# A change to a kernel

A Trainium2 kernel in Tile for eight cores. Each change is traced through the code before it is run; then its result is given, and at the end why.

## The inputs

The reference program's inputs, by name, type and shape, before any split over the cores:

~~~text
x: bfloat16 [8, 2048, 64]
adj: bfloat16 [2048, 2048]
L0_gnn_H: bfloat16 [2048, 64]
L0_gnn_W: bfloat16 [64, 64]
L0_gnn_W_ind: bfloat16 [64, 64]
L0_gnn_a_node: bfloat16 [64]
L0_gnn_a_gn: bfloat16 [64]
L0_gnn_a_ge: bfloat16 [64]
L0_gnn_fcW: bfloat16 [64, 128]
L0_gnn_fcb: bfloat16 [128]
L0_gnn_av: bfloat16 [128]
L1_gnn_W: bfloat16 [64, 64]
L2_gnn_node_embeddings: bfloat16 [2048, 16]
L2_gnn_weights_pool: bfloat16 [16, 4, 64, 64]
L2_gnn_bias_pool: bfloat16 [16, 64]
L3_gnn_intervention_value: bfloat16 [1, 64]
L3_gnn_W1: bfloat16 [64, 128]
L3_gnn_b1: bfloat16 [64]
L3_gnn_W2: bfloat16 [64, 64]
L3_gnn_b2: bfloat16 [64]
~~~

## The kernel

This version passes the check below. Parts that the changes do not touch are left out, as marked.

~~~python
import concourse.bass as bass
from concourse import mybir
BF = mybir.dt.bfloat16
F32 = mybir.dt.float32
I32 = mybir.dt.int32
ALU = mybir.AluOpType
ACTF = mybir.ActivationFunctionType
AX = mybir.AxisListType.X
G8 = [list(range(8))]
NEG = 1.0e9
EPS = 1e-5
NT = 8
CAP = 512
def input_shard_spec():
    return {}
def exchange(tc, dst, src, pattern, mode="repeat"):
    with tc.collective(replica_groups=G8, shared_outs=[dst], sems=1) as cc:
        (recv,) = cc.sems
        inc = cc.remote_dma_broadcast_einops(dst, src, remote_sem=recv, **{mode: pattern})
        cc.wait_inc(recv, inc, acquire=[dst])
def kernel(tc, ins, outs):
    nc = tc.nc
    V, S_, P_, T = nc.vector, nc.scalar, nc.gpsimd, nc.tensor
    pid = nc.sync.partition_id()
    from contextlib import ExitStack
    with ExitStack() as es:
        cst = es.enter_context(tc.sbuf_pool(name="cst", bufs=1))
        pp = es.enter_context(tc.psum_pool(name="pp", bufs=1))
        midctx = tc.sbuf_pool(name="mid", bufs=1, side="right")
        mid = midctx.__enter__()
        lw = es.enter_context(tc.sbuf_pool(name="lw", bufs=1))
        earlyctx = tc.sbuf_pool(name="early", bufs=1)
        ear = earlyctx.__enter__()
        cur = [mid]
        def e_(shape, dt=BF, name="e"):
            return ear.tile(shape, dt, name=name)
        wk = mid
        def c(shape, dt=BF, name="c"):
            return cur[0].tile(shape, dt, name=name)
        def k_(shape, dt=BF, name="k"):
            return cst.tile(shape, dt, name=name)
        def big(shape=[128, 512], dt=F32):
            return pp.tile(shape, dt, tag="big", bufs=4, name="big")
        def acc(shape=[128, 512], dt=F32):
            return pp.tile(shape, dt, tag="acc", bufs=2, name="acc")
        def sm(shape, dt=F32):
            return pp.tile(shape, dt, tag="sm", bufs=2, name="sm")
# ... lines 48 to 50 left out
        idf = k_([128, 128], F32, name="idf")
        V.memset(idf[:], 1.0)
        P_.affine_select(out=idf[:], in_=idf[:], compare_op=ALU.is_equal, fill=0.0, base=0,
                         pattern=[[-1, 128]], channel_multiplier=1)
        idb = k_([128, 128], name="idb")
        V.tensor_copy(out=idb[:], in_=idf[:])
        onesb = k_([128, 128], name="onesb")
        V.memset(onesb[:], 1.0)
        ub = c([128, 128], name="ub")
# ... lines 60 to 66 stand in the diff
        onesf = c([64, 128], F32, name="onesf")
        V.memset(onesf[:], 1.0)
        x = ins["x"]
        H = ins["L0_gnn_H"]
        emb = ins["L2_gnn_node_embeddings"]
        ld = nc.sync.dma_start
        hn = e_([128, 16, 64], name="hn")
        ld(out=hn[:], in_=H[:, :].rearrange("(p k) e -> p k e", k=16))
        w0 = c([64, 64], name="w0")
        S_.dma_start(out=w0[:], in_=ins["L0_gnn_W"][:, :])
        a3 = c([64, 3], name="a3")
        for i, k in enumerate(("L0_gnn_a_node", "L0_gnn_a_gn", "L0_gnn_a_ge")):
            S_.dma_start(out=a3[:, i:i + 1], in_=ins[k][:].rearrange("(p o) -> p o", o=1))
        xbe = e_([128, 16, 64], name="xbe")
        ld(out=xbe[:].rearrange("p k f -> p (k f)").unsqueeze(1),
# ... lines 82 to 84 left out
        fcb = c([128, 1], name="fcb")
        ld(out=fcb[:], in_=ins["L0_gnn_fcb"][:].rearrange("(p o) -> p o", o=1))
        av = c([128, 1], name="av")
        ld(out=av[:], in_=ins["L0_gnn_av"][:].rearrange("(p o) -> p o", o=1))
        adjl = ear.tile([128, 2, 2048], BF, tag="adjl", name="adjl")
        ld(out=adjl[:].rearrange("p t m -> p (t m)").unsqueeze(1),
           in_=ins["adj"][:, :].rearrange("(p r t) m -> p r (t m)", r=8, t=2)[:, bass.ds(pid, 1), :])
        hl = c([128, 2, 64], name="hl")
        ld(out=hl[:].rearrange("p t e -> p (t e)").unsqueeze(1),
           in_=H[:, :].rearrange("(p r t) e -> p r (t e)", r=8, t=2)[:, bass.ds(pid, 1), :])
        xl = c([128, 2, 8, 64], name="xl")
# ... lines 96 to 98 left out
        embn = k_([128, 16, 16], name="embn")
        ld(out=embn[:], in_=emb[:, :].rearrange("(p k) d -> p k d", k=16))
        embl = c([128, 2, 16], name="embl")
# ... lines 102 to 122 left out
        bpool = k_([16, 64], name="bpool")
# ... lines 124 to 128 left out
        def evac(i, out, in_):
            if i % 2:
                S_.copy(out=out, in_=in_)
            else:
                V.tensor_copy(out=out, in_=in_)
        def bdiag(src, name):
            o = c([128, 128], name=name)
            V.memset(o[:], 0.0)
            V.tensor_copy(out=o[0:64, 0:64], in_=src)
            V.tensor_copy(out=o[64:128, 64:128], in_=src)
            return o
        wext = c([65, 66], name="wext")
# ... lines 141 to 145 left out
        wad = c([128, 6], name="wad")
        V.memset(wad[:], 0.0)
        capt = e_([128, 16, 64], F32, name="capt")
        V.tensor_scalar(out=capt[:], in0=hn[:], scalar1=0.0, scalar2=3.0e38, op0=ALU.is_gt, op1=ALU.mult)
        ps = sm([64, 64], BF)
        T.transpose(out=ps[:], in_=w0[:], identity=idb[0:64, 0:64])
        wt2 = c([64, 2, 64], name="wt2")
        V.tensor_copy(out=wt2[:], in_=ps[:].unsqueeze(1).to_broadcast([64, 2, 64]))
        ps = sm([128, 3])
        T.matmul(ps[:], lhsT=wt2[:].rearrange("p a f -> p (a f)"), rhs=a3[:], start=True, stop=True)
        wa = c([128, 3], F32, name="wa")
        V.tensor_copy(out=wa[:], in_=ps[:])
        V.tensor_copy(out=wad[0:64, 0:1], in_=wa[0:64, 0:1])
        V.tensor_copy(out=wad[64:128, 1:2], in_=wa[64:128, 0:1])
        V.tensor_tensor(out=wad[0:64, 2:3], in0=wa[0:64, 0:1], in1=wad[0:64, 0:1], op=ALU.subtract)
        V.tensor_tensor(out=wad[64:128, 3:4], in0=wa[64:128, 0:1], in1=wad[64:128, 1:2], op=ALU.subtract)
        V.tensor_copy(out=wad[0:64, 4:5], in_=wa[0:64, 1:2])
        V.tensor_copy(out=wad[64:128, 5:6], in_=wa[64:128, 1:2])
        xT2 = e_([128, 8, 128], name="xT2")
        ps = big([128, 8, 128], BF)
        for j in range(8):
            T.transpose(out=ps[:, j, :], in_=xbe[:, 2 * j:2 * j + 2, :].rearrange("p k f -> p (k f)"), identity=idb[:])
        V.tensor_copy(out=xT2[:, 0:4], in_=ps[:, 0:4])
        S_.copy(out=xT2[:, 4:8], in_=ps[:, 4:8])
        ps = sm([128, 16])
        for j in range(8):
            for g in range(2):
                T.matmul(ps[:, 2 * j:2 * j + 2], lhsT=xT2[:, j, :], rhs=wad[:, 2 * g:2 * g + 2], start=(g == 0), stop=(g == 1))
        sraw = c([128, 16], F32, name="sraw")
# ... lines 175 to 180 stand in the diff
        mx = c([128, 64], F32, name="mx")
        V.tensor_reduce(out=mx[:], in_=L[:].rearrange("p k e -> p e k"), axis=AX, op=ALU.max)
        adjTl = lw.tile([128, 16, 256], BF, tag="adjTl", name="adjTl")
        adjT = k_([128, 8, 16, 256], name="adjT")
        def adj_tr(h):
            ps = big([128, 2, 256], BF)
            for k2 in range(2):
                k = h * 2 + k2
                for t in range(2):
                    T.transpose(out=ps[:, k2, t * 128:t * 128 + 128], in_=adjl[:, t, k::16], identity=idb[:])
            S_.copy(out=adjTl[:, h * 2:h * 2 + 2, :], in_=ps[:])
        ps = sm([64, 128])
        T.transpose(out=ps[:], in_=mx[:], identity=idf[:])
        m64 = c([64, 1], F32, name="m64")
        V.tensor_reduce(out=m64[:], in_=ps[:], axis=AX, op=ALU.max)
        md = c([64, 64], F32, name="md")
# ... lines 197 to 219 stand in the diff
        V.tensor_reduce(out=cnt[:], in_=h01l[:], axis=AX, op=ALU.add)
        zz = c([128, 2], F32, name="zz")
        V.tensor_scalar(out=zz[:], in0=cnt[:], scalar1=0.0, scalar2=None, op0=ALU.is_equal)
        nz = c([128, 2], BF, name="nz")
        V.tensor_scalar(out=nz[:], in0=cnt[:], scalar1=0.0, scalar2=None, op0=ALU.is_gt)
        heff = e_([128, 2, 64], F32, name="heff")
        V.tensor_tensor(out=heff[:], in0=h01l[:], in1=zz[:].unsqueeze(2).to_broadcast([128, 2, 64]), op=ALU.max)
        V.scalar_tensor_tensor(out=cnt[:], in0=zz[:], scalar=64.0, in1=cnt[:], op0=ALU.mult, op1=ALU.add)
        cntb = c([128, 2], name="cntb")
# ... lines 229 to 244 stand in the diff
        V.tensor_scalar(out=aggf[:], in0=ps[:, 0:64], scalar1=rden[:], scalar2=None, op0=ALU.mult)
        ex = c([64, 64], F32, name="ex")
        S_.activation(out=ex[:], in_=aggf[:], func=ACTF.Exp)
        V.tensor_scalar(out=payf[0:64, 32:33], in0=ps[:, 65:66], scalar1=rden[:], scalar2=None, op0=ALU.mult)
        V.tensor_copy(out=pay[0:64, 0:64], in_=aggf[:])
# ... lines 250 to 257 stand in the diff
                for k in range(16):
                    for h in range(2):
                        T.matmul(ps[h * 64:h * 64 + 64, :], lhsT=xs[:, 2 * j + h, k, :], rhs=adjTl[:, k, :],
                                 start=(k == 0), stop=(k == 15))
                    if k % 4 == 3:
                        if k == 15:
                            S_.copy(out=xiT[:, j, :], in_=ps[:])
                        yield
        indg = ind_chunks()
        def fill(n=1):
            for _ in range(n):
                next(indg, None)
        for h in range(4, 8):
# ... lines 271 to 276 stand in the diff
        T.matmul(ps[:], lhsT=fcw2[0:64, :], rhs=heT[:], start=True, stop=True)
        incl = e_([128, 2, 64], F32, name="incl")
        for t in range(2):
            V.tensor_tensor_scan(out=incl[:, t, :], data0=onesb[:, 0:64], data1=heff[:, t, :], initial=base[:, t:t + 1],
                                 op0=ALU.mult, op1=ALU.add)
        iq = e_([128, 2, 64], I32, name="iq")
        V.tensor_scalar(out=iq[:], in0=incl[:], scalar1=-1.0, scalar2=None, op0=ALU.add)
# ... lines 284 to 294 stand in the diff
                T.matmul(ps[:, t:t + 1], lhsT=adjTl[:, k, t * 128:t * 128 + 128], rhs=onesb[:, 0:1],
                         start=(k == 0), stop=(k == 15))
        V.tensor_copy(out=payf[:, 34:36], in_=ps[:])
        rdeg = c([128, 2], F32, name="rdeg")
        V.tensor_scalar(out=rdeg[:], in0=payf[:, 34:36], scalar1=1.0, scalar2=None, op0=ALU.max)
        V.reciprocal(out=rdeg[:], in_=rdeg[:])
        aggf32 = k_([128, 8, 36], F32, name="aggA")
        with tc.collective(replica_groups=G8, shared_outs=[aggf32[:], adjT[:]], sems=5) as cc:
            def adjq(q):
                dst = adjT[:, :, q * 4:q * 4 + 4, :].rearrange("p r k c -> p r (k c)")
                inc = cc.remote_dma_broadcast_einops(
                    dst, adjTl[:, q * 4:q * 4 + 4, :].rearrange("p k c -> p (k c)"), remote_sem=cc.sems[q],
                    repeat="R p f -> S p R f")
                cc.wait_inc(cc.sems[q], inc, acquire=[dst])
            inc = cc.remote_dma_broadcast_einops(aggf32[:], payf[:], remote_sem=cc.sems[4], repeat="R p f -> S p R f")
            cc.wait_inc(cc.sems[4], inc, acquire=[aggf32[:]])
# ... lines 311 to 350 stand in the diff
        ps = big([128, NT, 128], BF)
        for j in range(NT):
            T.transpose(out=ps[:, j, :], in_=OE[:, j, :], identity=idb[:])
        V.tensor_copy(out=OET[:], in_=ps[:])
        S_.mul(out=OEN[:], in_=ps[:], mul=-1.0)
        nzp = c([128, NT], F32, name="nzp")
        ps = sm([128, NT])
        for j in range(NT):
# ... lines 359 to 364 stand in the diff
        lgl = c([128, 2, 8], name="lgl")
        V.tensor_tensor(out=lgl[:], in0=aggf32[:, :, 32:34].rearrange("p b i -> p i b"), in1=lgh[:], op=ALU.subtract)
        agb, seh, agl, sel = lgh[:, 0, :], lgh[:, 1, :], lgl[:, 0, :], lgl[:, 1, :]
        ps = sm([128, NT, 8])
        for j in range(NT):
            T.matmul(ps[:, j, :], lhsT=SS[:, j, :], rhs=hgl[:, j // 4, :], start=True, stop=False)
            T.matmul(ps[:, j, :], lhsT=OET[:, j, :], rhs=agb, start=False, stop=False)
            T.matmul(ps[:, j, :], lhsT=OET[:, j, :], rhs=agl, start=False, stop=True)
# ... lines 373 to 403 stand in the diff
        zps, uus = {}, {}
        def pd(j):
            dp = big([128, 8, 64])
            T.matmul(dp[:], lhsT=SS[:, j, :], rhs=hloc[:, j // 4, :], start=True, stop=False)
            T.matmul(dp[:], lhsT=OEN[:, j, :], rhs=agr, start=False, stop=True)
            zps[j] = wk.tile([128, 8, 64], BF, tag="zp", bufs=2, name="zp")
            V.tensor_tensor(out=zps[j][:], in0=dp[:], in1=bc(beta, j), op=ALU.mult)
        def pz(j):
            ap_ = big([128, 8, 64])
            T.matmul(ap_[:], lhsT=OET[:, j, :], rhs=agr, start=True, stop=False)
            T.matmul(ap_[:], lhsT=idb[:], rhs=zps[j][:], start=False, stop=True)
            ee = wk.tile([128, 8, 64], BF, tag="ee", bufs=2, name="ee")
            S_.activation(out=ee[:], in_=ap_[:], func=ACTF.Exp)
            rr = wk.tile([128, 8, 64], BF, tag="rr", bufs=2, name="rr")
            S_.activation(out=rr[:], in_=ap_[:], func=ACTF.Relu)
            zps[j] = ee, rr
        def pq(j):
            ee, rr = zps[j]
            qq = wk.tile([128, 8, 64], BF, tag="qq", bufs=2, name="qq")
            V.scalar_tensor_tensor(out=qq[:], in0=ee[:], scalar=1.0, in1=rr[:], op0=ALU.min, op1=ALU.add)
            uu = wk.tile([128, 8, 64], BF, tag="uu", bufs=3, name="uu")
            V.scalar_tensor_tensor(out=uu[:], in0=qq[:], scalar=-1.0, in1=bc(wgt, j), op0=ALU.add, op1=ALU.mult)
            uus[j] = uu
        def pn(j):
            t = j // 4
            T.matmul(num[t][:], lhsT=ST[:, j, :], rhs=uus[j][:], start=(j % 4 == 0), stop=(j % 4 == 3))
            if j % 4 == 3:
                V.tensor_tensor(out=gg[:, t, :].rearrange("p (b f) -> p b f", b=8), in0=num[t][:],
                                in1=rdn[:, t, :].unsqueeze(2).to_broadcast([128, 8, 64]), op=ALU.mult)
        wibd = bdiag(wi[:], "wibd")
        fcz = c([128, 2, 128], name="fcz")
        V.memset(fcz[:], 0.0)
        V.tensor_copy(out=fcz[0:64, 0], in_=fcw2[0:64, :])
        V.tensor_copy(out=fcz[64:128, 1], in_=fcw2[0:64, :])
        scs = c([128, 2, 2, 8], F32, name="scs")
        mean = c([128, 2], name="mean")
# ... lines 440 to 461 stand in the diff
        xlc = xl
        v4 = lambda a: a[:].rearrange("p t (b f) -> p t b f", b=8)
        bc8 = lambda a: a.unsqueeze(2).to_broadcast([128, 8, 64])
        xm = c([128, 2, 8], F32, name="xm")
        im = c([128, 2, 8], F32, name="im")
        gm = c([128, 2, 8], F32, name="gm")
        def x_mean():
            ps = sm([128, 2, 8])
            for t in range(2):
                for j in range(4):
                    T.matmul(ps[:, t, 2 * j:2 * j + 2], lhsT=xlT[:, j, t * 128:t * 128 + 128], rhs=mean[:], start=True, stop=True)
            V.tensor_copy(out=xm[:], in_=ps[:])
            for t in range(2):
                P_.tensor_tensor(out=xlc[:, t], in0=xl[:, t], in1=bc8(xm[:, t, :]), op=ALU.subtract)
        def industry(t):
            ps = big()
            for j in range(4):
# ... lines 479 to 492 stand in the diff
            P_.tensor_tensor(out=xlc[:, t], in0=xlc[:, t], in1=ggc[:, t], op=ALU.add)
            V.tensor_tensor(out=cc_[:, t, :], in0=scs[:, 0, t, :], in1=psc[:, 0, :], op=ALU.subtract)
            S_.activation(out=cc_[:, t, :], in_=cc_[:, t, :], func=ACTF.Tanh, scale=0.5)
            V.tensor_scalar(out=cc_[:, t, :], in0=cc_[:, t, :], scalar1=0.5, scalar2=0.5, op0=ALU.mult, op1=ALU.add)
# ... lines 497 to 503 stand in the diff
            for i in range(4):
                T.transpose(out=ps[:, i * 128:i * 128 + 128], in_=embn[:, q * 4 + i, :], identity=idb[:])
            evac(q, embT[:, q * 512:q * 512 + 512], ps[:])
        elT = c([16, 256], name="elT")
        ps = sm([16, 256], BF)
        for t in range(2):
            T.transpose(out=ps[:, t * 128:t * 128 + 128], in_=embl[:, t, :], identity=idb[:])
        V.tensor_copy(out=elT[:], in_=ps[:])
        aptTl = lw.tile([128, 16, 256], BF, tag="adjTl", name="aptTl")
        apl = ear.tile([128, 2, 2048], BF, tag="adjl", name="apl")
        ast = {}
        def apt_mm(t):
            m4 = c([128, 4], F32, name="m4_%d" % t)
            gps = [acc(), acc(), big(), big()]
            for q in range(4):
                T.matmul(gps[q][:], lhsT=elT[:, t * 128:t * 128 + 128], rhs=embT[:, q * 512:q * 512 + 512], start=True, stop=True)
                V.tensor_reduce(out=m4[:, q:q + 1], in_=gps[q][:], axis=AX, op=ALU.max)
            nm = c([128, 1], F32, name="nm%d" % t)
            V.tensor_reduce(out=nm[:], in_=m4[:], axis=AX, op=ALU.max)
            V.tensor_scalar(out=nm[:], in0=nm[:], scalar1=0.0, scalar2=-1.0, op0=ALU.max, op1=ALU.mult)
            ast[t] = gps, nm
        def apt_exp(t):
            gps, nm = ast[t]
            enm = c([128, 1], F32, name="enm%d" % t)
            S_.activation(out=enm[:], in_=nm[:], func=ACTF.Exp)
            ep = ear.tile([128, 4, 512], BF, tag="ep", name="ep")
            for q in range(4):
                S_.activation(out=ep[:, q, :], in_=gps[q][:], func=ACTF.Exp, bias=nm[:])
            ast[t] = ep, enm
        def apt_nrm(t):
            ep, enm = ast[t]
            ssum = c([128, 1], F32, name="ssum%d" % t)
            V.tensor_scalar(out=ep[:], in0=ep[:], scalar1=enm[:], scalar2=0.0, op0=ALU.max, op1=ALU.add,
                            accum_out=ssum[:])
            rs = c([128, 1], F32, name="rs%d" % t)
            V.reciprocal(out=rs[:], in_=ssum[:])
            V.tensor_scalar(out=apl[:, t, :], in0=ep[:].rearrange("p q c -> p (q c)"), scalar1=rs[:], scalar2=None, op0=ALU.mult)
        def apt_tr(h):
            ps = big([128, 2, 256], BF)
            for k2 in range(2):
                k = h * 2 + k2
# ... lines 545 to 583 stand in the diff
        V.tensor_scalar(out=onec[:], in0=cc_[:, 1, 0:1], scalar1=0.0, scalar2=1.0, op0=ALU.mult, op1=ALU.add)
        epst = k_([128, 1], F32, name="epst")
        V.tensor_scalar(out=epst[:], in0=onec[:], scalar1=EPS, scalar2=None, op0=ALU.mult)
        x1l = mid.tile([128, 8, 2, 64], BF, tag="hloc", name="x1l")
        for t in range(2):
            norm(nc, wk, epst, dds[t], x1l[:, :, t, :], 8)
        x1 = k_([128, 16, 64], name="x1")
        with tc.collective(replica_groups=G8, shared_outs=[x1[:]], sems=1, stream="x1") as cc:
            dst = x1[:].rearrange("p (r t) f -> p r (t f)", t=2)
            inc = cc.remote_dma_broadcast_einops(dst, x1l[:].rearrange("p b t f -> p b (t f)"), remote_sem=cc.sems[0],
                                                 rearrange="R p S f -> S p R f")
            cc.wait_inc(cc.sems[0], inc, acquire=[dst])
# ... lines 596 to 598 left out
        def tr64(src, name, dup=True):
            ps = sm([64, 64], BF)
            T.transpose(out=ps[:], in_=src, identity=idb[0:64, 0:64])
            o = k_([128 if dup else 64, 64], name=name)
# ... lines 603 to 606 left out
        def center(ap, shape, name, out):
            m = k_(shape[:-1], F32, name=name)
            V.tensor_reduce(out=m[:], in_=ap, axis=AX, op=ALU.add)
            V.tensor_scalar(out=m[:], in0=m[:], scalar1=-1.0 / 64, scalar2=None, op0=ALU.mult)
            P_.tensor_tensor(out=out, in0=ap, in1=m[:].unsqueeze(len(shape) - 1).to_broadcast(shape), op=ALU.add)
# ... lines 612 to 615 left out
        V.tensor_copy(out=degA[:], in_=aggf32[:, :, 34:36])
        dinv = k_([128, 16], F32, name="dinv")
        S_.activation(out=dinv[:], in_=degA[:].rearrange("p r t -> p (r t)"), func=ACTF.Sqrt, bias=onec[:])
        V.reciprocal(out=dinv[:], in_=dinv[:])
        embf = k_([128, 16, 16], F32, name="embf")
        V.tensor_copy(out=embf[:], in_=embn[:])
        def tapp(ps, lhs, ch, k0, k1, last=True):
# ... lines 623 to 640 left out
        y1 = k_([128, 16, 64], name="y1")
        for ch in range(4):
            V.tensor_tensor(out=y1[:, 4 * ch:4 * ch + 4, :], in0=x1[:, 4 * ch:4 * ch + 4, :],
                            in1=dinv[:, 4 * ch:4 * ch + 4].unsqueeze(2).to_broadcast([128, 4, 64]), op=ALU.mult)
        a12 = k_([128, 16, 2, 64], name="a12")
        apx = k_([128, 16, 2, 64], name="apx")
        y1k = lambda k: y1[:, k, :]
        def app1(ch):
            ps = big()
            tapp(ps, y1k, ch, 0, 16, False)
            for i in range(4):
                h = i % 2
                T.matmul(ps[h * 64:h * 64 + 64, i * 128:i * 128 + 128], lhsT=y1k(4 * ch + i), rhs=idb[:],
                         start=False, stop=(i >= 2))
            return tev(ps)
        def post1(ch, uT):
            ps = acc([128, 4, 64])
            for i in range(4):
                pmm(ps, i, uT, i * 128, w1c[:], True, True)
            z = lw.tile([128, 4, 64], F32, tag="z", bufs=2, name="z")
            cs = slice(4 * ch, 4 * ch + 4)
# ... lines 662 to 667 stand in the diff
        u[1] = app1(1)
        post1(0, u[0])
        for h in range(4):
            apt_tr(h)
        u[2] = app1(2)
# ... lines 673 to 678 stand in the diff
        weT = tr64(w31[:, 64:128], "weT")
        w2T = tr64(w32[:], "w2T", False)
        w2c = k_([64, 64], name="w2c")
# ... lines 682 to 689 stand in the diff
        m2T = k_([128, 64], name="m2T")
        V.tensor_copy(out=m2T[0:64, :], in_=ps[:, 0:64])
        V.tensor_copy(out=m2T[64:128, :], in_=ps[:, 0:64])
        m1T = k_([64, 64], name="m1T")
        V.tensor_copy(out=m1T[:], in_=ps[:, 64:128])
        ps = sm([1, 128])
        T.matmul(ps[:, 0:64], lhsT=b2col[:], rhs=weT[0:64, :], start=True, stop=True)
        T.matmul(ps[:, 64:128], lhsT=b2col[:], rhs=wvT[:], start=True, stop=True)
        wrow = k_([1, 128], F32, name="wrow")
        V.tensor_copy(out=wrow[:], in_=ps[:])
        V.tensor_tensor(out=wrow[:, 64:128], in0=wrow[:, 64:128], in1=b1row[:], op=ALU.add)
        rst = k_([128, 3, 64], name="rst")
        V.memset(rst[:], 0.0)
        V.tensor_copy(out=rst[0:64, 0], in_=wvT[:])
        V.tensor_copy(out=rst[96:97, 0], in_=b1row[:])
        V.tensor_copy(out=rst[0:64, 1], in_=m1T[:])
        V.tensor_copy(out=rst[64:65, 1], in_=wrow[:, 0:64])
        V.tensor_copy(out=rst[96:97, 1], in_=wrow[:, 64:128])
        V.tensor_copy(out=rst[0:64, 2], in_=w2c[:])
        V.tensor_copy(out=rst[96:97, 2], in_=b2c[:])
        ps = sm([16, 128])
        T.transpose(out=ps[:], in_=degA[:].rearrange("p r t -> p (r t)"), identity=idf[:])
        degT = k_([16, 128], name="degT")
        V.tensor_copy(out=degT[:], in_=ps[:])
        degd = nc.dram_tensor("degd", [16, 128], BF)
        nc.sync.dma_start(out=degd[:, :], in_=degT[:])
        V.tensor_tensor(out=praw[64:128, 1], in0=praw[64:128, 1], in1=praw[64:128, 0], op=ALU.subtract)
# ... lines 717 to 748 stand in the diff
        def ev(i, out, in_):
            if i % 2:
                S_.copy(out=out, in_=in_)
            else:
                V.tensor_copy(out=out, in_=in_)
        pa1 = [big([128, 4, 64]) for _ in range(4)]
# ... lines 755 to 764 left out
        for ch in range(4):
            P_.tensor_tensor(out=xb2[:, 4 * ch:4 * ch + 4, :], in0=apx[:, 4 * ch:4 * ch + 4, 1, :],
                             in1=eb[:, 4 * ch:4 * ch + 4, :], op=ALU.add)
        pkA = c([128, 2048], name="pkA")
        pkB = c([128, 2048], name="pkB")
        def pack(dst, src, ch):
            ps = sm([128, 512], BF)
            for i in range(4):
                T.transpose(out=ps[:, i * 128:i * 128 + 128], in_=src[:, 4 * ch + i].rearrange("p a f -> p (a f)"), identity=idb[:])
            ev(ch + 1, dst[:, ch * 512:ch * 512 + 512], ps[:])
# ... lines 775 to 832 left out
        V.tensor_copy(out=v0[:], in_=x3[:, 0, :])
        V.tensor_copy(out=v0[0:1, :], in_=iv[:])
        vk = lambda k: v0[:] if k == 0 else x3[:, k, :]
        outS = aptp.tile([128, 8, 16, 64], BF, tag="aptT", name="outS")
# ... lines 837 to 845 left out
        def post3(s, ch, uT, hN):
            src, dst = hTs[s % 2], hTs[(s + 1) % 2]
# ... lines 848 to 865 left out
        def fin(ch):
# ... lines 867 to 872 left out
            dst = outS[:, :, 4 * ch:4 * ch + 4, :].rearrange("p b k f -> p b (k f)")
            inc = co.remote_dma_broadcast_einops(dst, xo[:, 4 * ch:4 * ch + 4, :].rearrange("p k f -> p (k f)"),
                                                 remote_sem=co.sems[ch], repeat="R p f -> S p R f")
            co.wait_inc(co.sems[ch], inc, acquire=[dst])
# ... lines 877 to 881 left out
        before = [lambda: ds(14), lambda: ds(15)]
        cctx = None
        for s in range(3):
            hN = wk.tile([128, 16, 64], BF, tag="hN", bufs=2, name="hN") if s < 2 else None
            if s == 2:
                cctx = tc.collective(replica_groups=G8, shared_outs=[outS[:]], sems=4, stream="out")
# ... lines 888 to 935 left out
def norm(nc, wk, epst, z, out, n, mul=None):
# ... lines 937 to 941 left out
    nc.vector.reciprocal(out=v[:], in_=v[:])
    (mul or nc.vector).tensor_tensor(out=out, in0=z[:], in1=v[:].unsqueeze(2).to_broadcast([128, n, 64]), op=ALU.mult)
~~~

## The check

Each version is built for the chip and then run in the instruction-level simulator with its race detector on. The run must end, and the outputs must be finite and agree with the reference within bounds. A version can fail by a data race, a semaphore race, a deadlock, NaN or inf, wrong values, a read of memory that it has not written, or a refusal by the build. The simulator fills memory that was never written with NaN and refuses most reads of bytes that still belong to an earlier tile. Tile gives a tile its slot at its first write; tiles of one tag take their slots in the order in which the code first writes them, while other ready work may be reordered; a deadlock over slots is found when the kernel is built.

## Change 1, to the kernel above

~~~diff
--- before.py
+++ after.py
@@ -60,7 +60,7 @@
         V.memset(ub[:], 1.0)
         P_.affine_select(out=ub[:], in_=ub[:], compare_op=ALU.is_gt, fill=0.0, base=0,
                          pattern=[[1, 128]], channel_multiplier=-1)
-        iof = e_([128, CAP], F32, name="iof")
+        iof = ear.tile([128, CAP], F32, tag="ep", name="iof")
         P_.iota(iof[:], pattern=[[1, CAP]], base=0, channel_multiplier=0, allow_small_or_imprecise_dtypes=True)
         pid1 = c([128, 1], F32, name="pid1")
         P_.iota(pid1[:], pattern=[[1, 1]], base=1, channel_multiplier=1, allow_small_or_imprecise_dtypes=True)
@@ -175,6 +175,7 @@
         V.tensor_copy(out=sraw[:], in_=ps[:])
         sA = c([128, 16], F32, name="sA")
         V.scalar_tensor_tensor(out=sA[:], in0=sraw[:], scalar=0.2, in1=sraw[:], op0=ALU.mult, op1=ALU.max)
+        wbd = bdiag(w0[:], "wbd")
         L = capt
         V.scalar_tensor_tensor(out=L[:], in0=capt[:], scalar=-NEG, in1=sA[:].unsqueeze(2).to_broadcast([128, 16, 64]),
                                op0=ALU.add, op1=ALU.min)
@@ -197,23 +198,6 @@
         V.tensor_scalar(out=md[:], in0=idf[0:64, 0:64], scalar1=m64[:], scalar2=None, op0=ALU.mult)
         psm = sm([128, 64])
         T.matmul(psm[:], lhsT=onesf[:], rhs=md[:], start=True, stop=True)
-        adj_tr(0)
-        adj_tr(1)
-        V.tensor_copy(out=wext[0:64, 0:64], in_=w0[:])
-        V.tensor_copy(out=wext[0:64, 65:66], in_=wa[0:64, 2:3])
-        pA = e_([128, 16, 64], name="pA")
-        for q in range(2):
-            qs = slice(8 * q, 8 * q + 8)
-            V.tensor_tensor(out=L[:, qs], in0=L[:, qs], in1=psm[:].unsqueeze(1).to_broadcast([128, 8, 64]), op=ALU.subtract)
-            S_.activation(out=pA[:, qs], in_=L[:, qs], func=ACTF.Exp)
-        adj_tr(2)
-        adj_tr(3)
-        psA = sm([128, 64])
-        for k in range(16):
-            T.matmul(psA[0:64, :], lhsT=xbe[:, k, :], rhs=pA[:, k, :], start=(k == 0), stop=(k == 15))
-            T.matmul(psA[64:128, :], lhsT=onesb[:, 0:64], rhs=pA[:, k, :], start=(k == 0), stop=(k == 15))
-        fcbf = c([128, 1], F32, name="fcbf")
-        V.tensor_copy(out=fcbf[:], in_=fcb[:])
         h01l = e_([128, 2, 64], F32, name="h01l")
         V.tensor_scalar(out=h01l[:], in0=hl[:], scalar1=0.0, scalar2=None, op0=ALU.is_gt)
         cnt = c([128, 2], F32, name="cnt")
@@ -229,16 +213,47 @@
         V.tensor_copy(out=cntb[:], in_=cnt[:])
         nbl = c([128, 2, 64], name="nbl")
         V.tensor_scalar(out=nbl[:], in0=heff[:], scalar1=-1.0, scalar2=NEG, op0=ALU.add, op1=ALU.mult)
-        ps = sm([128, 2])
-        T.matmul(ps[:], lhsT=ub[:], rhs=cntb[:], start=True, stop=True)
+        psb = sm([128, 2])
+        T.matmul(psb[:], lhsT=ub[:], rhs=cntb[:], start=True, stop=True)
+        adj_tr(0)
+        adj_tr(1)
+        V.tensor_copy(out=wext[0:64, 0:64], in_=w0[:])
+        V.tensor_copy(out=wext[0:64, 65:66], in_=wa[0:64, 2:3])
+        pA = e_([128, 16, 64], name="pA")
+        for q in range(2):
+            qs = slice(8 * q, 8 * q + 8)
+            V.tensor_tensor(out=L[:, qs], in0=L[:, qs], in1=psm[:].unsqueeze(1).to_broadcast([128, 8, 64]), op=ALU.subtract)
+            S_.activation(out=pA[:, qs], in_=L[:, qs], func=ACTF.Exp)
         base = c([128, 2], F32, name="base")
-        V.tensor_copy(out=base[:], in_=ps[:])
+        V.tensor_copy(out=base[:], in_=psb[:])
         end = c([128, 2], F32, name="end")
         V.tensor_tensor(out=end[:], in0=base[:], in1=cnt[:], op=ALU.add)
+        SS = c([128, NT, 128], name="SS")
+        for t in range(2):
+            t2 = ear.tile([128, CAP], BF, tag="t2", name="t2")
+            V.tensor_scalar(out=t2[:], in0=iof[:], scalar1=end[:, t:t + 1], scalar2=None, op0=ALU.is_ge)
+            V.scalar_tensor_tensor(out=SS[:, t * 4:t * 4 + 4, :].rearrange("p j s -> p (j s)"), in0=iof[:],
+                                   scalar=base[:, t:t + 1], in1=t2[:], op0=ALU.is_ge, op1=ALU.subtract)
+        adj_tr(2)
+        adj_tr(3)
+        psA = sm([128, 64])
+        for k in range(16):
+            T.matmul(psA[0:64, :], lhsT=xbe[:, k, :], rhs=pA[:, k, :], start=(k == 0), stop=(k == 15))
+            T.matmul(psA[64:128, :], lhsT=onesb[:, 0:64], rhs=pA[:, k, :], start=(k == 0), stop=(k == 15))
+        fcbf = c([128, 1], F32, name="fcbf")
+        V.tensor_copy(out=fcbf[:], in_=fcb[:])
+        xlT = c([128, 4, 256], name="xlT")
+        xiT = c([128, 4, 256], name="xiT")
         axT = c([65, 64], name="axT")
         V.tensor_copy(out=axT[:], in_=psA[0:65, :])
         ps = sm([64, 66])
         T.matmul(ps[:], lhsT=axT[:], rhs=wext[:], start=True, stop=True)
+        psx = big([128, 4, 256], BF)
+        for j in range(4):
+            for t in range(2):
+                T.transpose(out=psx[:, j, t * 128:t * 128 + 128], in_=xl[:, t, 2 * j:2 * j + 2, :], identity=idb[:])
+        for hh in range(2):
+            evac(hh, xlT[:, 2 * hh:2 * hh + 2], psx[:, 2 * hh:2 * hh + 2])
         rden = c([64, 1], F32, name="rden")
         V.reciprocal(out=rden[:], in_=ps[:, 64:65])
         aggf = c([64, 64], F32, name="aggf")
@@ -250,8 +265,6 @@
         V.tensor_scalar(out=ex[:], in0=ex[:], scalar1=1.0, scalar2=-1.0, op0=ALU.min, op1=ALU.add)
         he = c([64, 64], name="he")
         V.scalar_tensor_tensor(out=he[:], in0=aggf[:], scalar=0.0, in1=ex[:], op0=ALU.max, op1=ALU.add)
-        xlT = c([128, 4, 256], name="xlT")
-        xiT = c([128, 4, 256], name="xiT")
         def ind_chunks():
             for j in range(4):
                 ps = big([128, 256])
@@ -271,6 +284,16 @@
             adj_tr(h)
         ps = sm([64, 64], BF)
         T.transpose(out=ps[:], in_=he[:], identity=idb[0:64, 0:64])
+        hloc = mid.tile([128, 2, 512], BF, tag="hloc", name="hloc")
+        hgl = c([128, 2, 8], name="hgl")
+        psg = sm([128, 2, 8])
+        for t in range(2):
+            psh = big()
+            for j in range(4):
+                T.matmul(psh[:, j * 128:j * 128 + 128], lhsT=xlT[:, j, t * 128:t * 128 + 128], rhs=wbd[:], start=True, stop=True)
+                T.matmul(psg[:, t, 2 * j:2 * j + 2], lhsT=xlT[:, j, t * 128:t * 128 + 128], rhs=wad[:, 4:6], start=True, stop=True)
+            S_.copy(out=hloc[:, t, :], in_=psh[:])
+        V.tensor_copy(out=hgl[:], in_=psg[:])
         heT = c([64, 64], name="heT")
         V.tensor_copy(out=heT[:], in_=ps[:])
         ps = sm([128, 64])
@@ -284,11 +307,22 @@
         V.tensor_scalar(out=iq[:], in0=iq[:], scalar1=127, scalar2=None, op0=ALU.bitwise_and)
         qm = c([128, 2, 64], name="qm")
         V.scalar_tensor_tensor(out=qm[:], in0=iq[:], scalar=1.0, in1=heff[:], op0=ALU.add, op1=ALU.mult)
+        ST = c([128, NT, 128], name="ST")
+        pst = big([128, NT, 128], BF)
+        for j in range(NT):
+            T.transpose(out=pst[:, j, :], in_=SS[:, j, :], identity=idb[:])
+        S_.copy(out=ST[:], in_=pst[:])
         thA = c([128, 64], name="thA")
         S_.activation(out=thA[:], in_=ps[:], func=ACTF.Tanh, bias=fcbf[:])
         ps = sm([64, 1])
         T.matmul(ps[:], lhsT=thA[:], rhs=av[:], start=True, stop=True)
         V.tensor_copy(out=payf[0:64, 33:34], in_=ps[:])
+        pso = sm([128, NT, 64])
+        for j in range(NT):
+            T.matmul(pso[:, j, :], lhsT=SS[:, j, :], rhs=qm[:, j // 4, :], start=True, stop=True)
+        OE = mid.tile([128, NT, 128], BF, tag="OE", name="OE")
+        P_.memset(OE[:, :, 64:128], 0.0)
+        V.tensor_scalar(out=OE[:, :, 0:64], in0=pso[:], scalar1=pid1[:], scalar2=None, op0=ALU.is_equal)
         ps = sm([128, 2])
         for t in range(2):
             for k in range(16):
@@ -311,40 +345,6 @@
             for q in range(4):
                 adjq(q)
         aggA = aggf32[:].rearrange("p b f -> p (b f)").bitcast(BF).rearrange("p (b f) -> p b f", b=8)
-        SS = c([128, NT, 128], name="SS")
-        for t in range(2):
-            t2 = ear.tile([128, CAP], BF, tag="t2", name="t2")
-            V.tensor_scalar(out=t2[:], in0=iof[:], scalar1=end[:, t:t + 1], scalar2=None, op0=ALU.is_ge)
-            V.scalar_tensor_tensor(out=SS[:, t * 4:t * 4 + 4, :].rearrange("p j s -> p (j s)"), in0=iof[:],
-                                   scalar=base[:, t:t + 1], in1=t2[:], op0=ALU.is_ge, op1=ALU.subtract)
-        ps = big([128, 4, 256], BF)
-        for j in range(4):
-            for t in range(2):
-                T.transpose(out=ps[:, j, t * 128:t * 128 + 128], in_=xl[:, t, 2 * j:2 * j + 2, :], identity=idb[:])
-        for hh in range(2):
-            evac(hh, xlT[:, 2 * hh:2 * hh + 2], ps[:, 2 * hh:2 * hh + 2])
-        wbd = bdiag(w0[:], "wbd")
-        ST = c([128, NT, 128], name="ST")
-        ps = big([128, NT, 128], BF)
-        for j in range(NT):
-            T.transpose(out=ps[:, j, :], in_=SS[:, j, :], identity=idb[:])
-        S_.copy(out=ST[:], in_=ps[:])
-        ps = sm([128, NT, 64])
-        for j in range(NT):
-            T.matmul(ps[:, j, :], lhsT=SS[:, j, :], rhs=qm[:, j // 4, :], start=True, stop=True)
-        OE = mid.tile([128, NT, 128], BF, tag="OE", name="OE")
-        P_.memset(OE[:, :, 64:128], 0.0)
-        V.tensor_scalar(out=OE[:, :, 0:64], in0=ps[:], scalar1=pid1[:], scalar2=None, op0=ALU.is_equal)
-        hloc = mid.tile([128, 2, 512], BF, tag="hloc", name="hloc")
-        hgl = c([128, 2, 8], name="hgl")
-        psg = sm([128, 2, 8])
-        for t in range(2):
-            ps = big()
-            for j in range(4):
-                T.matmul(ps[:, j * 128:j * 128 + 128], lhsT=xlT[:, j, t * 128:t * 128 + 128], rhs=wbd[:], start=True, stop=True)
-                T.matmul(psg[:, t, 2 * j:2 * j + 2], lhsT=xlT[:, j, t * 128:t * 128 + 128], rhs=wad[:, 4:6], start=True, stop=True)
-            S_.copy(out=hloc[:, t, :], in_=ps[:])
-        V.tensor_copy(out=hgl[:], in_=psg[:])
         fill(2)
         OET = c([128, NT, 128], name="OET")
         OEN = c([128, NT, 128], name="OEN")
@@ -359,6 +359,17 @@
             T.matmul(ps[:, j:j + 1], lhsT=SS[:, j, :], rhs=nz[:, j // 4:j // 4 + 1], start=True, stop=True)
         V.tensor_copy(out=nzp[:], in_=ps[:])
         fill(4)
+        embT = e_([16, 2048], name="embT")
+        for q in range(4):
+            ps = big([16, 512], BF)
+            for i in range(4):
+                T.transpose(out=ps[:, i * 128:i * 128 + 128], in_=embn[:, q * 4 + i, :], identity=idb[:])
+            evac(q, embT[:, q * 512:q * 512 + 512], ps[:])
+        elT = c([16, 256], name="elT")
+        ps = sm([16, 256], BF)
+        for t in range(2):
+            T.transpose(out=ps[:, t * 128:t * 128 + 128], in_=embl[:, t, :], identity=idb[:])
+        V.tensor_copy(out=elT[:], in_=ps[:])
         agr = aggA[:, :, 0:64]
         lgh = c([128, 2, 8], name="lgh")
         V.tensor_copy(out=lgh[:], in_=aggf32[:, :, 32:34].rearrange("p b i -> p i b"))
@@ -373,31 +384,6 @@
         beta = c([128, NT, 8], F32, name="beta")
         S_.activation(out=beta[:], in_=ps[:], func=ACTF.Tanh, scale=0.5)
         V.tensor_scalar(out=beta[:], in0=beta[:], scalar1=0.5, scalar2=0.5, op0=ALU.mult, op1=ALU.add)
-        sd = c([128, 8, 64], name="sd")
-        V.tensor_tensor(out=sd[:], in0=idb[:, 0:64].unsqueeze(1).to_broadcast([128, 8, 64]),
-                        in1=seh.unsqueeze(2).to_broadcast([128, 8, 64]), op=ALU.mult)
-        mng = c([128, 2, 8], name="mng")
-        for t in range(2):
-            ps = big([128, 8, 64])
-            T.matmul(ps[:], lhsT=onesb[:], rhs=sd[:], start=True, stop=False)
-            T.matmul(ps[:], lhsT=idb[:], rhs=nbl[:, t, :].unsqueeze(1).to_broadcast([128, 8, 64]), start=False, stop=True)
-            V.tensor_reduce(out=mng[:, t, :], in_=ps[:], axis=AX, op=ALU.max, negate=True)
-        wgt = c([128, NT, 8], F32, name="wgt")
-        wgb = c([128, NT, 8], name="wgb")
-        ps = sm([128, NT, 8])
-        for j in range(NT):
-            T.matmul(ps[:, j, :], lhsT=SS[:, j, :], rhs=mng[:, j // 4, :], start=True, stop=False)
-            T.matmul(ps[:, j, :], lhsT=OET[:, j, :], rhs=seh, start=False, stop=False)
-            T.matmul(ps[:, j, :], lhsT=OET[:, j, :], rhs=sel, start=False, stop=True)
-        V.tensor_tensor(out=wgt[:], in0=ps[:], in1=nzp[:].unsqueeze(2).to_broadcast([128, NT, 8]), op=ALU.mult)
-        S_.activation(out=wgt[:], in_=wgt[:], func=ACTF.Exp)
-        V.tensor_copy(out=wgb[:], in_=wgt[:])
-        psd = sm([128, 2, 8])
-        for t in range(2):
-            for j in range(4):
-                T.matmul(psd[:, t, :], lhsT=ST[:, 4 * t + j, :], rhs=wgb[:, 4 * t + j, :], start=(j == 0), stop=(j == 3))
-        rdn = c([128, 2, 8], F32, name="rdn")
-        V.reciprocal(out=rdn[:], in_=psd[:])
         num = [acc([128, 8, 64]) for _ in range(2)]
         gg = c([128, 2, 512], name="gg")
         bc = lambda a, j: a[:, j, :].unsqueeze(2).to_broadcast([128, 8, 64])
@@ -440,22 +426,26 @@
         V.memset(mean[:], 0.0)
         V.memset(mean[0:64, 0:1], 1.0 / 64)
         V.memset(mean[64:128, 1:2], 1.0 / 64)
-        def scores(si, src, t):
-            ps = big([128, 4, 128], BF)
+        def scores(src, t):
+            ps = sm([128, 4, 128], BF)
             for j in range(4):
                 T.transpose(out=ps[:, j, :], in_=src[:, t, j * 128:j * 128 + 128], identity=idb[:])
             TT = wk.tile([128, 4, 128], BF, tag="TT", bufs=2, name="TT")
             S_.copy(out=TT[:], in_=ps[:])
+            yield
+            ths = []
+            for h in range(2):
+                pss = sm([128, 512])
+                T.matmul(pss[:], lhsT=fcz[:, h, :], rhs=TT[:], start=True, stop=True)
+                th = wk.tile([128, 4, 128], BF, tag="th", bufs=4, name="th")
+                S_.activation(out=th[:], in_=pss[:].rearrange("p (a b) -> p a b", a=4), func=ACTF.Tanh, bias=fcbf[:])
+                ths.append(th)
+            yield
             psc = sm([128, 2, 8])
             for j in range(4):
                 T.matmul(psc[:, 1, 2 * j:2 * j + 2], lhsT=TT[:, j, :], rhs=mean[:], start=True, stop=True)
-            for h in range(2):
-                pss = big()
-                T.matmul(pss[:], lhsT=fcz[:, h, :], rhs=TT[:], start=True, stop=True)
-                th = wk.tile([128, 4, 128], BF, tag="th", bufs=2, name="th")
-                S_.activation(out=th[:], in_=pss[:].rearrange("p (a b) -> p a b", a=4), func=ACTF.Tanh, bias=fcbf[:])
-                for j in range(4):
-                    T.matmul(psc[:, 0, 2 * j + h:2 * j + h + 1], lhsT=th[:, j, :], rhs=av[:], start=True, stop=True)
+                for h in range(2):
+                    T.matmul(psc[:, 0, 2 * j + h:2 * j + h + 1], lhsT=ths[h][:, j, :], rhs=av[:], start=True, stop=True)
             return psc
         ind = c([128, 2, 512], name="ind")
         indc = c([128, 2, 8, 64], name="indc")
@@ -479,14 +469,15 @@
                 T.matmul(ps[:, j * 128:j * 128 + 128], lhsT=xiT[:, j, t * 128:t * 128 + 128], rhs=wibd[:], start=True, stop=True)
             S_.mul(out=ind[:, t, :], in_=ps[:], mul=rdeg[:, t:t + 1])
         def ind_scores(t):
-            psc = scores(0, ind, t)
+            psc = yield from scores(ind, t)
             V.tensor_copy(out=scs[:, 0, t, :], in_=psc[:, 0, :])
             V.tensor_copy(out=im[:, t, :], in_=psc[:, 1, :])
             P_.tensor_tensor(out=indc[:, t], in0=v4(ind)[:, t], in1=bc8(im[:, t, :]), op=ALU.subtract)
         ggc = mid.tile([128, 2, 8, 64], BF, tag="OE", name="ggc")
         cc_ = c([128, 2, 8], F32, name="cc_")
+        dds = {}
         def gg_scores(t):
-            psc = scores(1, gg, t)
+            psc = yield from scores(gg, t)
             V.tensor_copy(out=gm[:, t, :], in_=psc[:, 1, :])
             V.tensor_tensor(out=ggc[:, t], in0=v4(gg)[:, t], in1=bc8(gm[:, t, :]), op=ALU.subtract)
             V.tensor_tensor(out=indc[:, t], in0=indc[:, t], in1=ggc[:, t], op=ALU.subtract)
@@ -497,7 +488,7 @@
             dd = wk.tile([128, 8, 64], F32, tag="dd", bufs=2, name="dd")
             V.tensor_tensor(out=dd[:], in0=indc[:, t], in1=bc8(cc_[:, t, :]), op=ALU.mult)
             V.tensor_tensor(out=dd[:], in0=dd[:], in1=xlc[:, t], op=ALU.add)
-            return dd
+            dds[t] = dd
         embT = e_([16, 2048], name="embT")
         for q in range(4):
             ps = big([16, 512], BF)
@@ -545,39 +536,59 @@
                 for t in range(2):
                     T.transpose(out=ps[:, k2, t * 128:t * 128 + 128], in_=apl[:, t, k * 128:k * 128 + 128], identity=idb[:])
             evac(h, aptTl[:, h * 2:h * 2 + 2, :], ps[:])
+        sd = c([128, 8, 64], name="sd")
+        V.tensor_tensor(out=sd[:], in0=idb[:, 0:64].unsqueeze(1).to_broadcast([128, 8, 64]),
+                        in1=seh.unsqueeze(2).to_broadcast([128, 8, 64]), op=ALU.mult)
         pd(0)
         pd(1)
+        mng = c([128, 2, 8], name="mng")
+        for t in range(2):
+            ps = big([128, 8, 64])
+            T.matmul(ps[:], lhsT=onesb[:], rhs=sd[:], start=True, stop=False)
+            T.matmul(ps[:], lhsT=idb[:], rhs=nbl[:, t, :].unsqueeze(1).to_broadcast([128, 8, 64]), start=False, stop=True)
+            V.tensor_reduce(out=mng[:, t, :], in_=ps[:], axis=AX, op=ALU.max, negate=True)
+        fill(4)
+        pz(0)
+        wgt = c([128, NT, 8], F32, name="wgt")
+        wgb = c([128, NT, 8], name="wgb")
+        ps = sm([128, NT, 8])
+        for j in range(NT):
+            T.matmul(ps[:, j, :], lhsT=SS[:, j, :], rhs=mng[:, j // 4, :], start=True, stop=False)
+            T.matmul(ps[:, j, :], lhsT=OET[:, j, :], rhs=seh, start=False, stop=False)
+            T.matmul(ps[:, j, :], lhsT=OET[:, j, :], rhs=sel, start=False, stop=True)
+        V.tensor_tensor(out=wgt[:], in0=ps[:], in1=nzp[:].unsqueeze(2).to_broadcast([128, NT, 8]), op=ALU.mult)
+        S_.activation(out=wgt[:], in_=wgt[:], func=ACTF.Exp)
+        V.tensor_copy(out=wgb[:], in_=wgt[:])
+        psd = sm([128, 2, 8])
+        for t in range(2):
+            for j in range(4):
+                T.matmul(psd[:, t, :], lhsT=ST[:, 4 * t + j, :], rhs=wgb[:, 4 * t + j, :], start=(j == 0), stop=(j == 3))
+        rdn = c([128, 2, 8], F32, name="rdn")
+        V.reciprocal(out=rdn[:], in_=psd[:])
+        fill(4)
+        industry(0)
+        industry(1)
         x_mean()
+        g0, g1 = ind_scores(0), ind_scores(1)
+        g2 = gg_scores(0)
         for j in range(NT):
-            pz(j)
+            if j:
+                pz(j)
             if j + 2 < NT:
                 pd(j + 2)
             pq(j)
             if j:
                 pn(j - 1)
-            if j < 5:
-                fill(2)
-            if j == 4:
-                industry(0)
-                industry(1)
-                ind_scores(0)
-            if j == 5:
-                dd0 = None
-                ind_scores(1)
+            if j < 3:
+                next(g0, None)
+                next(g1, None)
+            if j >= 4:
+                next(g2, None)
         pn(NT - 1)
-        dds = [gg_scores(0)]
-        dds.append(gg_scores(1))
-        embT = e_([16, 2048], name="embT")
-        for q in range(4):
-            ps = big([16, 512], BF)
-            for i in range(4):
-                T.transpose(out=ps[:, i * 128:i * 128 + 128], in_=embn[:, q * 4 + i, :], identity=idb[:])
-            evac(q, embT[:, q * 512:q * 512 + 512], ps[:])
-        elT = c([16, 256], name="elT")
-        ps = sm([16, 256], BF)
-        for t in range(2):
-            T.transpose(out=ps[:, t * 128:t * 128 + 128], in_=embl[:, t, :], identity=idb[:])
-        V.tensor_copy(out=elT[:], in_=ps[:])
+        for _ in g2:
+            pass
+        for _ in gg_scores(1):
+            pass
         apt_mm(0)
         apt_exp(0)
         onec = k_([128, 1], F32, name="onec")
@@ -662,6 +673,14 @@
             V.tensor_tensor(out=z[:], in0=ps[:], in1=dinv[:, cs].unsqueeze(2).to_broadcast([128, 4, 64]), op=ALU.mult)
             V.tensor_tensor(out=z[:], in0=z[:], in1=x1[:, cs, :], op=ALU.add)
             norm(nc, lw, epst, z, apx[:, cs, 1, :], 4)
+        bpc = k_([16, 64], name="bpc")
+        center(bpool[:].unsqueeze(1), [16, 1, 64], "bpm", bpc[:].unsqueeze(1))
+        eb = k_([128, 16, 64], name="eb")
+        for h in range(2):
+            ps = sm([128, 8, 64])
+            for i in range(8):
+                T.matmul(ps[:, i, :], lhsT=embT[:, (8 * h + i) * 128:(8 * h + i) * 128 + 128], rhs=bpc[:], start=True, stop=True)
+            S_.copy(out=eb[:, 8 * h:8 * h + 8, :], in_=ps[:])
         u = {}
         u[0] = app1(0)
         apt_nrm(1)
@@ -673,6 +692,18 @@
         post1(1, u[1])
         for h in range(4, 8):
             apt_tr(h)
+        earlyctx.__exit__(None, None, None)
+        midctx.__exit__(None, None, None)
+        aptp = es.enter_context(tc.sbuf_pool(name="aptp", bufs=1, reuse_waits="tile"))
+        aptT = aptp.tile([128, 8, 16, 256], BF, tag="aptT", name="aptT")
+        with tc.collective(replica_groups=G8, shared_outs=[aptT[:]], sems=4, stream="apt") as cc:
+            for q in range(4):
+                dst = aptT[:, :, q * 4:q * 4 + 4, :].rearrange("p r k c -> p r (k c)")
+                inc = cc.remote_dma_broadcast_einops(
+                    dst, aptTl[:, q * 4:q * 4 + 4, :].rearrange("p k c -> p (k c)"), remote_sem=cc.sems[q],
+                    repeat="R p f -> S p R f")
+                cc.wait_inc(cc.sems[q], inc, acquire=[dst])
+        cur[0] = wk = es.enter_context(tc.sbuf_pool(name="late", bufs=1, side="right", reuse_waits="tile"))
         u[3] = app1(3)
         post1(2, u[2])
         wvT = tr64(w31[:, 0:64], "wvT", False)
@@ -682,8 +713,6 @@
         center(w2T[:].unsqueeze(1), [64, 1, 64], "w2m", w2c[:].unsqueeze(1))
         b2c = k_([1, 64], name="b2c")
         center(b2row[:].unsqueeze(1), [1, 1, 64], "b2m", b2c[:].unsqueeze(1))
-        bpc = k_([16, 64], name="bpc")
-        center(bpool[:].unsqueeze(1), [16, 1, 64], "bpm", bpc[:].unsqueeze(1))
         ps = sm([64, 128])
         T.matmul(ps[:, 0:64], lhsT=w32[:], rhs=weT[0:64, :], start=True, stop=True)
         T.matmul(ps[:, 64:128], lhsT=w32[:], rhs=wvT[:], start=True, stop=True)
@@ -717,32 +746,14 @@
         V.tensor_scalar(out=praw[64:128, 0], in0=praw[64:128, 0], scalar1=2.0, scalar2=None, op0=ALU.mult)
         pw = praw
         center(praw[:].rearrange("p q d o -> p (q d) o"), [128, 32, 64], "pwm", pw[:].rearrange("p q d o -> p (q d) o"))
-        eb = k_([128, 16, 64], name="eb")
-        for h in range(2):
-            ps = sm([128, 8, 64])
-            for i in range(8):
-                T.matmul(ps[:, i, :], lhsT=embT[:, (8 * h + i) * 128:(8 * h + i) * 128 + 128], rhs=bpc[:], start=True, stop=True)
-            S_.copy(out=eb[:, 8 * h:8 * h + 8, :], in_=ps[:])
         m0.__exit__(None, None, None)
-        earlyctx.__exit__(None, None, None)
-        midctx.__exit__(None, None, None)
-        aptp = es.enter_context(tc.sbuf_pool(name="aptp", bufs=1, reuse_waits="tile"))
-        aptT = aptp.tile([128, 8, 16, 256], BF, tag="aptT", name="aptT")
-        with tc.collective(replica_groups=G8, shared_outs=[aptT[:]], sems=4, stream="apt") as cc:
-            for q in range(4):
-                dst = aptT[:, :, q * 4:q * 4 + 4, :].rearrange("p r k c -> p r (k c)")
-                inc = cc.remote_dma_broadcast_einops(
-                    dst, aptTl[:, q * 4:q * 4 + 4, :].rearrange("p k c -> p (k c)"), remote_sem=cc.sems[q],
-                    repeat="R p f -> S p R f")
-                cc.wait_inc(cc.sems[q], inc, acquire=[dst])
-        cur[0] = wk = es.enter_context(tc.sbuf_pool(name="late", bufs=1, side="right", reuse_waits="tile"))
         PE = mybir.EngineType.PE
         ms = tc.manual_schedule(engines={PE})
         ms.__enter__()
         hTs = [c([128, 2048], name="hTx%d" % i) for i in range(2)]
         for hTx in hTs:
-            V.memset(hTx[64:128, :], 0.0)
-            V.memset(hTx[96:97, :], 1.0)
+            P_.memset(hTx[64:128, :], 0.0)
+            P_.memset(hTx[96:97, :], 1.0)
             nc.sync.dma_start(out=hTx[64:65, :], in_=degd[:, :].rearrange("(o a) b -> o (a b)", o=1))
         x2k = lambda k: apx[:, k, 1, :]
         a1k = lambda k: a12[:, k, 0, :]
~~~

### Trace

1. Hunks in order.
 - 60: `iof` moves to tag "ep" in `ear`.
 - 175: `wbd = bdiag(w0[:], "wbd")` moves up.
 - 197, 229: count and `psb` work moves before `adj_tr(0)`; `SS` is built early; `psx` (big) fills `xlT`.
 - 250, 271: `xlT`, `xiT` are declared earlier; `hloc`, `hgl`, `psg` (sm) and `psh` (big) move up.
 - 284, 311: `ST`, `pst`, `pso`, `OE` move above the first collective; the old copies go.
 - 359: a first `embT`/`elT` build is added; 373 removes `sd`, `mng`, `wgt`, `rdn`.
 - 440, 479, 497: `scores` becomes a generator on tag "sm", with `th` at bufs=4; `dds` becomes a dict.
 - 545: the main loop is re-ordered; `fill(4)` appears twice and `if j < 5: fill(2)` goes; `embT` is no longer built after the loop.
 - 662, 673, 682, 717: `bpc`, `eb` move up; early/mid exits, `aptp`, the "apt" collective and `late` move up; two memsets go to `P_`.

2. Does `iof` collide with `ep`? `iof` is 512 × 4 = 2048 B; `ep` is 4 × 512 × 2 = 4096 B, so the slot is 4096 B. The last reads of `iof` are the two `SS` trips, far before `ep` is first written in `apt_exp(0)`. One after the other in one slot closes it.

3. Slots of "sm" (2) in the early part. `psm` and `psb` are both live across `adj_tr(0)`. The next sm tile, `psA`, is first written after the `L` subtraction has read `psm` and `V.tensor_copy(out=base[:], in_=psb[:])` has read `psb`. Next, the he-transpose `ps` and `psg` are both live; `V.tensor_copy(out=hgl[:], in_=psg[:])` and the `heT` copy precede the `fcw2` matmul. For the Tanh, `ps` waits while `pst` uses tag big, so no third sm tile is open. `pso` comes after the `[64, 1]` tile is copied to `payf`. No cycle shows.

4. New names in the early part. `wbd` reads `w0`, loaded at the top, and `bdiag` is defined earlier. `psg` reads `wad[:, 4:6]`, written by two copies from `wa`. `xlT` is written by both `evac` calls from `psx` before `psh` reads it. `qm` precedes `pso`; `SS` precedes `pst`. `pid1` comes from the iota at the top. Each has its writer in front.

5. PSUM groups. `psg` and `psh` are separate tiles, hence separate banks; each matmul there is `start=True, stop=True` on its own columns, so a cleared bit costs no partial sum. `pso` is 8 × 64 × 4 = 2048 B, exactly one bank. `psc` gets only single-matmul groups.

6. `embT` is built twice, at hunk 359 and again in the context of hunk 497. Is the slot ever free for the second? The first has writes but no reader before the second, so it releases; the readers, `apt_mm` and `eb`, take the second. `elT` is alike. `eb` reads `embT` before `earlyctx.__exit__`. This is waste, not harm.

7. Generators. `g0` and `g1` are advanced at j = 0, 1, 2: transpose and `TT`; two `th` each; then `psc` with the tail, ending by StopIteration, which `next(g0, None)` swallows. `TT` needs 2 of 2, `th` needs 4 of 4. `g2` starts at j = 4, after `pn(3)` in the same trip has written `gg[:, 0]`, and finishes at j = 6. `gg_scores(1)` follows `pn(7)`. `scs`, `indc`, `xlc` are written before use. `dds[t]` is set for 0 and 1.

8. `ind_chunks` writes `xiT`. Each j runs k = 0..15 and yields at k = 3, 7, 11, 15, so 4 × 4 = 16 steps. The evacuation `S_.copy(out=xiT[:, j, :], in_=ps[:])` happens only at k == 15, in steps 4, 8, 12 and 16. Before the change the calls were `fill(2)`, `fill(4)` and five trips of `fill(2)` (j = 0..4): 2 + 4 + 10 = 16, with `industry(0)` after the last. After it: `fill(2)` behind the first collective, `fill(4)` behind `nzp`, `fill(4)` before `pz(0)`, `fill(4)` behind `rdn`: 2 + 4 + 4 + 4 = 14.

9. Is there a further fill? All lines from the definition of `indg` to `industry(1)` are printed or in the diff. The `adj_tr(h)` loop for h = 4..7 has no fill, and the new main loop has none. Fourteen steps stop at j = 3, k = 7. Steps 15 and 16 never run, anywhere.

10. What reads the missing part? `industry(t)` runs `for j in range(4)` with `lhsT=xiT[:, j, t * 128:t * 128 + 128]`. At j = 3 it reads `xiT[:, 3, 0:128]`, then `[128:256]`. `xiT = c([128, 4, 256])` has no memset, and its only writer is the copy in step 8, for j = 0, 1, 2. Those 512 B per partition are read with no write ever made. Tile can wait only on an existing writer, so no edge helps. The tile has its own name in `mid` with bufs=1, so no earlier tile of that tag supplied bytes. The unwritten fill is NaN, which would go through `ind`, Tanh scores and `dd` to the outputs.

11. Does the half-open big tile hang the build? Its last accessor is the k = 7 matmul, so its release depends on nothing unissued. No deadlock from that.

12. Remaining places. `m0` now exits after the early and mid exits; where it is entered is left out, so nothing rests on it. `apt_tr(7)`, the last reader of `apl`, precedes the early exit. The `P_` memsets write SBUF, which GpSimd may do; the Trainium skill's PSUM page bars it only from PSUM.

13. Weighing: steps 8 to 10 are certain on every schedule, and the Python count alone decides them. The forecast is a read of never-written `xiT[:, 3]` by `industry(0)`; if the check reports only the effect, NaN appears instead.

Verdict before the run: it reads memory that it has not written, or goes out of bounds (chance of passing: 3 in 100).

### Result

The version read memory that it had not written, or went out of bounds.

~~~text
concourse.bass_interp.WorkerFailure: Worker process crashed during simulation: 1 (exit code 1), 2 (exit code 1), 3 (exit code 1), 4 (exit code 1), 5 (exit code 1), 6 (exit code 1), 7 (exit code 1), 8 (exit code 1)
Worker 1 raised RuntimeError: Attempt to read data for sbuf tensor xiT_356 (id: 66) accessed memory that's uninitialized
(The other workers' errors are in this exception's `raised`, and on stderr.)
~~~

## Trying a fix

Steps 8 to 10 found this fault: the message on worker 1 names `xiT_356` as uninitialized, matching the unwritten `xiT[:, 3]` that `industry(0)` reads. The repair supplies fill steps 15 and 16 immediately before that call, where they complete the open chunk.

~~~diff
--- before.py
+++ after.py
@@ -566,5 +566,5 @@
         rdn = c([128, 2, 8], F32, name="rdn")
         V.reciprocal(out=rdn[:], in_=psd[:])
-        fill(4)
+        fill(6)
         industry(0)
         industry(1)
~~~

The counts become 2 + 4 + 4 + 6 = 16, so the copy at j = 3, k = 15 writes `xiT[:, 3, :]` before either `industry` call. No tile is added, and the open big tile now gets its evacuation. The remaining risk is a later fault the crash hid, most likely around the earlier exits of `early` and `mid`, since left-out helpers such as `tev` may still use those pools. The build passed with these moves, so passing is likely. Chance of passing: 84 in 100.

The patched version passed the check.

The run confirms that `fill(6)` cures the fault: the two missing steps now write the last quarter of `xiT`. It does not confirm the result on a chip, where the patched version was not run. Nothing of the change is given up. By the count, the `fill(4)` in front of `pz(0)` could have been raised to six instead (not run). The forecast's risk about `tev` and the pools was a guess at left-out lines.

## Why change 1 failed

The deciding rule is in the code: `fill(n)` advances the generator by only n steps, and nothing drains what is left. Before the change, the loop's `if j < 5: fill(2)` made up the full count just in time, and its `industry(0)` came after the last of those calls.

A chip would be harmed: the values of that part are never computed there, so the matmul would take leftover bytes (not run).

The trace in hindsight. Steps 8 to 10 decided it, and they hold on a recount.

The result settles which symptom comes first: the read is refused, so the spread of NaN in step 10 was not seen. It also shows that the build was passed, which supports step 11. The releases of the unread `embT` in step 6 and of the half-open tile in step 11 were reasoned from slot rules rather than from printed lines. Step 12 set `m0` aside because its entry is left out. The patched version passed, so the check found no second fault behind the first.

To carry over. When a change moves or removes calls that advance a generator emitting instructions, add up the steps made before each reader and compare them with the steps up to the generator's last write of what that reader reads.
